# A change to a kernel

A Trainium2 kernel in raw Bass. Each change is traced through the code before it is run; then its result is given, and at the end why.

## The inputs

The reference program's inputs, by name, type and shape:

~~~text
x: float32 [2, 1024, 2048]
ctx_4096: float32 [2, 2048, 2048]
g_xattn: float32 [1]
g_ffn: float32 [1]
L0_xattn_x1_scale: float32 [1]
L0_xattn_x1_zp: float32 [1]
L0_xattn_x2_scale: float32 [1]
L0_xattn_x2_zp: float32 [1]
L0_ffn_route_w: float32 [8, 2048]
L0_ffn_A: float32 [8, 16, 2048]
L0_ffn_Bw: float32 [8, 2048, 16]
~~~

## The kernel

This version passes the check below. Parts that the changes do not touch are left out, as marked.

~~~python
from contextlib import ExitStack
import numpy as np
import concourse.bass as bass
from concourse import mybir
P = 128
B, M, D = 2, 1024, 2048
CTX = 2048
E, R = 8, 16
ER = E * R
TB = M // P
T = B * TB
KC = D // P
NW = 512
NB = D // NW
PIECES = 4
PK = KC // PIECES
WC = ER + E
GK = KC // 4
# ... lines 19 to 22 left out
TINY = 1e-30
G = 4
# ... lines 25 to 35 stand in the diff
def build(nc, x, ctx, g_x, g_f, x1_scale, x1_zp, x2_scale, x2_zp, route_w, A, Bw, out):
    f32, bf16, f16 = mybir.dt.float32, mybir.dt.bfloat16, mybir.dt.float16
# ... lines 38 to 47 left out
    with st:
# ... lines 49 to 52 left out
        def sem(name):
            return st.enter_context(nc.semaphore(name))
        s_x_loaded = [sem("x_loaded0"), sem("x_loaded1"), sem("x_loaded2"), sem("x_loaded3")]
# ... lines 56 to 59 left out
        s_b_loaded = sem("b_loaded")
        s_stored = [sem("stored0"), sem("stored1"), sem("stored2"), sem("stored3")]
# ... lines 62 to 64 left out
        s_idf_made = sem("idf_made")
# ... lines 66 to 68 left out
        s_eid_ready = sem("eid_ready")
# ... lines 70 to 80 left out
        s_cd_done = sem("cd_done")
        s_kdd_done = sem("kdd_done")
# ... lines 83 to 90 stand in the diff
        s_r_high = sem("r_high")
        s_a_low = sem("a_low")
        s_r_low = sem("r_low")
        s_b_permuted = sem("b_permuted")
        s_b_turned = sem("b_turned")
        s_b_raw = sem("b_raw")
# ... lines 97 to 105 left out
        s_bn1_done = sem("bn1_done")
        s_stats1 = sem("stats1")
# ... lines 108 to 111 left out
        s_affine1 = sem("affine1")
        s_q1_ready = sem("q1_ready")
# ... lines 114 to 120 stand in the diff
        s_bn2_done = sem("bn2_done")
        s_stats2 = sem("stats2")
# ... lines 123 to 126 left out
        s_y_ready = sem("y_ready")
        s_y_turned = sem("y_turned")
        s_y_high = sem("y_high")
        s_y_split = sem("y_split")
        s_yhi_made = sem("yhi_made")
        s_yf_made = sem("yf_made")
        s_ylo_made = sem("ylo_made")
        s_yhiT_loaded = sem("yhiT_loaded")
        s_yloT_loaded = sem("yloT_loaded")
# ... lines 136 to 162 left out
        c8 = sb("c8", [P, 3, PIECES, PK * NW], i8)
# ... lines 164 to 170 left out
        WT = sb("WT", [P, KC, 2 * WC], f16)
# ... lines 172 to 186 left out
        idf = sb("idf", [P, P], f32)
# ... lines 188 to 192 left out
        diag = pick
        diag8 = sb("diag8", [E, E], f32)
# ... lines 195 to 208 left out
        bn1 = sb("bn1", [P, 2, NB, 6], f32)
        bn2 = sb("bn2", [P, G, NB, 6], f32)
        mv1 = sb("mv1", [P, T, 2], f32)
# ... lines 212 to 219 left out
        wmax = sb("wmax", [P, 3], f32)
        rmax = sb("rmax", [E, 3], f32)
# ... lines 222 to 225 left out
        turn = [bank("turn0"), bank("turn1")]
        turnb = [t[:, :].bitcast(bf16) for t in turn]
        hp = bank("hp")
        wp = bank("wp")
# ... lines 230 to 232 left out
        a_nat = b_nat = c8f[1]
        b_raw = b_nat
        r_nat, b_perm = xs[0:E, 4, :], xs[:, 4, :]
        ynq = yn[:, :, :].rearrange("p a n -> p (a n)").bitcast(bf16)
        early = [yT[:, :, :, :].rearrange("p a k m -> p (a k m)").bitcast(f32), y[:, :], stage[:, 0, :], stage[:, 1, :]]
        def xcol(t, c0, c1):
            return xs[:, HOME[t], c0:c1] if HOME[t] < 5 else c8f[HOME[t] - 5][:, c0:c1]
        def q1T(t):
            if t in (2, 3):
                return ynq[:, (t - 2) * D:(t - 1) * D].rearrange("p (k m) -> p k m", k=KC)
            return qa[:, t % 2, :, :]
# ... lines 244 to 253 left out
        def in_q2(piece):
            nb, q = piece // PIECES % NB, piece % PIECES
# ... lines 256 to 262 stand in the diff
                return s_b_raw, 3 + b
            return s_y_split, 4 * YP[t] + 3 + b
        block_ = st.enter_context(nc.Block())
        @block_.sync
        def _(sp):
            def load_x(t):
                sp.dma_start(xcol(t, 0, D), x_t[t]).then_inc(s_x_loaded[t % 4], 16)
            def load_ctx(piece):
                b, nb, q = piece // EARLY, piece // PIECES % NB, piece % PIECES
                emptied = piece - 4 if piece < EARLY + 2 else piece - 2
                if piece in (EARLY, EARLY + 1):
                    emptied = piece - 2
                if emptied >= 0:
                    sp.wait_ge(s_ctx_affine, emptied + 1)
                sp.dma_start(place(piece).rearrange("p (c n) -> p c n", c=PK),
                             ctx_k[b, :, q * PK:(q + 1) * PK, nb * NW:(nb + 1) * NW]).then_inc(landed(piece)[0], 16)
            def load_x_after(t, gone):
                sp.wait_ge(s_stored[gone % 4], 16 * (gone // 4 + 1))
                load_x(t)
            def store(t):
# ... lines 283 to 297 stand in the diff
            load_ctx(0)
            load_ctx(1)
            load_ctx(2)
# ... lines 301 to 312 left out
            sp.wait_ge(s_a_turned, 4)
            sp.dma_start(b_nat.rearrange("p (e j r) -> p e (j r)", e=E, r=R),
                         B_v.rearrange("p e j r -> p e (j r)")).then_inc(s_b_loaded, 16)
            load_ctx(16)
            load_ctx(17)
# ... lines 318 to 341 stand in the diff
                        sp.wait_ge(s_ctx_ready, EARLY + 2 * (nb + 1))
                        sp.wait_ge(s_ctx_ready_act, 2 * (nb + 1))
                        load_x(t + 2)
# ... lines 345 to 360 stand in the diff
                sp.wait_ge(s_outp_read, NB * (T - 1) + 2 * (half + 1))
                sp.dma_start(out_t[T - 1][:, half * D // 2:(half + 1) * D // 2],
                             xcol(T - 1, half * D // 2, (half + 1) * D // 2)).then_inc(s_half_stored, 16)
# ... lines 364 to 367 left out
        def _(pool):
# ... lines 369 to 407 left out
            def widen_ctx(piece):
                if piece >= EARLY:
                    pool.wait_ge(s_main_done, UNIT[TB - 1, piece // PIECES % NB] + 1)
                pool.wait_ge(s_ctx_affine, piece + 1)
                pool.tensor_copy(in_q2(piece), c8_of(piece)).then_inc(s_ctx_ready, 1)
            def widen_x(t):
                pool.wait_ge(s_affine1, t + 1)
                pool.wait_ge(s_q1_seen, t)
                if t <= QD:
                    pool.wait_ge(s_q1T_turned, 2 * t)
                else:
# ... lines 419 to 436 stand in the diff
            second_norm(2)
            second_norm(3)
            first_norm(5)
# ... lines 440 to 461 left out
        def _(act):
# ... lines 463 to 466 left out
            def affine_ctx(piece):
                act.wait_ge(landed(piece)[0], landed(piece)[1])
                if 4 <= piece < EARLY + PIECES:
                    act.wait_ge(s_ctx_ready, piece - 3)
# ... lines 471 to 477 stand in the diff
                   .then_inc(s_ctx_affine, 1)
            def widen_ctx(piece):
                act.wait_ge(s_main_done, UNIT[TB - 1, piece // PIECES % NB] + 1)
                act.wait_ge(s_ctx_affine, piece + 1)
                act.activation(in_q2(piece), c8_of(piece), ACT.Copy).then_inc(s_ctx_ready_act, 1)
            def affine_x(t):
                act.wait_ge(s_norm1, t + 1)
                if t:
# ... lines 486 to 504 stand in the diff
                    act.wait_ge(s_y_turned, 4 * t)
                act.activation(y[:, :], xcol(t, 0, D), ACT.Identity, bias=sc2[:, t, 2:3], scale=sc2[:, t, 1:2])\
                   .then_inc(s_y_ready, 1)
            def norm_group(g):
# ... lines 509 to 515 stand in the diff
                act.wait_ge(s_y_turned, 4 * YP[t] + g + 1)
                if g == 0 and t:
                    act.wait_ge(s_h_done, t)
                act.activation(yT[:, 0, GK * g:GK * (g + 1), :].rearrange("p k m -> p (k m)"), turn[g % 2][:, :],
# ... lines 520 to 534 stand in the diff
                act.wait_ge(s_h_done, t + 1)
                act.activation(hs[:, :], hp[:, WC:2 * WC], ACT.Copy).then_inc(s_hs_done, 1)
            def take_wh(t):
                act.wait_ge(s_wh_turned, t + 1)
                act.activation(whT[:, :, :].rearrange("p a m -> p (a m)"), wph[:, 0:2 * P], ACT.Copy)\
                   .then_inc(s_whT_ready, 1)
# ... lines 541 to 545 left out
            affine_x(1)
            affine_ctx(2)
            affine_ctx(3)
            affine_x(2)
# ... lines 550 to 643 stand in the diff
                    widen_ctx(EARLY + 2 * PIECES + 2)
                    widen_ctx(EARLY + 2 * PIECES + 3)
            take_h(T - 2)
# ... lines 647 to 653 left out
            high_part(T - 1, 2)
            high_part(T - 1, 3)
            take_h(T - 1)
# ... lines 657 to 662 stand in the diff
            dve.reciprocal(inv[:, :], par[:, 0:2]).then_inc(s_inv_done, 1)
            dve.tensor_scalar(zpc[:, :], par[:, 2:4], ZC, None, ALU.subtract).then_inc(s_zpc_ready, 1)
            dve.tensor_scalar(dz[:, :], par[:, 2:4], -1.0, ZC, ALU.mult, ALU.add).then_inc(s_dz_done, 1)
            dve.tensor_scalar(nz[:, :], par[:, 2:4], ZC, None, ALU.not_equal).then_inc(s_nz_done, 1)
            dve.wait_ge(s_inv_done, 1)
# ... lines 668 to 680 stand in the diff
            dve.tensor_tensor(cc[:, :], c12[:, 0:1], th[:, 0:1], ALU.mult).then_inc(s_cc_done, 1)
            dve.wait_ge(s_cc_done, 1)
            dve.wait_ge(s_dz_done, 1)
            dve.tensor_scalar(cd[:, :], dz[:, :], cc[:, :], None, ALU.mult).then_inc(s_cd_done, 1)
# ... lines 685 to 695 left out
            def take_q1T(t):
                for half in range(2):
                    dve.wait_ge(s_q1T_turned, 2 * t + half + 1)
                    dve.tensor_copy(q1T(t)[:, half * KC // 2:(half + 1) * KC // 2, :].rearrange("p k m -> p (k m)"),
                                    turnb[half]).then_inc(s_q1T_dve, 1)
            def scale_of(dst, src, step):
                dve.tensor_reduce(dst[:, 0:1], src, AX.X, ALU.max, apply_absolute_value=True).then_inc(step, 1)
                dve.wait_ge(step, 1)
                dve.tensor_scalar(dst[:, 1:2], dst[:, 0:1], 1.0 / WS, TINY, ALU.mult, ALU.max).then_inc(step, 1)
# ... lines 705 to 715 stand in the diff
                dve.tensor_scalar(wsc[:, 1:2], bmax[:, 1:2], wsc[:, 0:1], None, ALU.mult).then_inc(s_wsc_step, 1)
                dve.tensor_scalar(rsc[:, :], rmax[:, 1:2], 1.0 / YS, None, ALU.mult).then_inc(s_wsc_step, 1)
                dve.wait_ge(s_wsc_step, 3)
                dve.tensor_scalar(diag[:, :], idf[:, :], wsc[:, 1:2], None, ALU.mult).then_inc(s_diag_ready, 1)
# ... lines 720 to 727 left out
            def see_q1(t):
                with dve.If(other_zp != 0):
                    row_sums(t)
                    dve.sem_inc(s_passed, 1)
                    dve.nop()
                dve.sem_inc(s_q1_seen, 1)
# ... lines 734 to 746 left out
            def tile_terms(t):
                with dve.If(other_zp != 0):
                    row_sums(t)
                    for nb in range(NB):
                        add_terms(t, nb)
                    dve.sem_inc(s_passed, 1)
                    dve.nop()
                dve.sem_inc(s_q1_seen, 1)
            def add_main(t, nb):
                c0, c1 = nb * NW, (nb + 1) * NW
                n = UNIT[t, nb]
                dve.wait_ge(s_main_done, n + 1)
                dve.scalar_tensor_tensor(out=xcol(t, c0, c1), in0=mainp[n % 2][:, :], scalar=cc[:, :],
                                         in1=xcol(t, c0, c1), op0=ALU.mult, op1=ALU.add).then_inc(s_main_added, 1)
                dve.wait_ge(s_main_added, n + 1)
                dve.bn_stats(bn2[:, t % G, nb, :], xcol(t, c0, c1)).then_inc(s_bn2_done, 1)
            def stats2_sum(t):
                dve.wait_ge(s_bn2_done, UNIT[t, NB - 1] + 1)
                dve.bn_aggr(mv2[:, t, :], bn2[:, t % G, :, :].rearrange("p a b -> p (a b)")).then_inc(s_stats2, 1)
            def low_part(t, g):
                dve.wait_ge(s_y_high, 4 * YP[t] + g + 1)
                span = slice(GK * g, GK * (g + 1))
# ... lines 769 to 777 stand in the diff
                dve.wait_ge(s_hs_done, n)
                dve.tensor_tensor(hl[:, :], hp[:, 0:WC], hs[:, :], ALU.add).then_inc(s_h_read, 1)
                dve.wait_ge(s_h_read, n)
                dve.tensor_tensor(hl[:, :], hl[:, :], wscale[:, :], ALU.mult).then_inc(s_hl_done, 1)
# ... lines 782 to 804 left out
                dve.scalar_tensor_tensor(out=whs[:, 1, :], in0=wh[:, :], scalar=am[:, 2:3], in1=whs[:, 0, :],
                                         op0=ALU.mult, op1=ALU.subtract).then_inc(s_wh_ready, 1)
                dve.wait_ge(s_tsc_done, n)
            def add_experts(t, g):
                dve.wait_ge(s_out_done, NB * t + g + 1)
# ... lines 810 to 823 stand in the diff
            widen_x(2)
            see_q1(2)
            take_q1T(2)
# ... lines 827 to 879 stand in the diff
            dve.wait_ge(s_scales_spread, 1)
# ... lines 881 to 942 stand in the diff
                gate(t - 2)
                add_main(t, 0)
                low_rows(t - 1)
                add_main(t, 1)
                add_experts(t - 2, 0)
                add_experts(t - 2, 1)
                add_main(t, 2)
                add_experts(t - 2, 2)
# ... lines 951 to 956 stand in the diff
            add_experts(T - 2, 1)
            add_experts(T - 2, 2)
            add_experts(T - 2, 3)
# ... lines 960 to 965 left out
        def _(pe):
# ... lines 967 to 978 left out
            def turn_q1(t):
                pe.wait_ge(s_q1_ready, t + 1)
                for half in range(2):
                    wait_turn("q", t, half)
                    for k in range(KC // 2):
                        c = half * KC // 2 + k
                        last = pe.transpose(turnb[half][:, k * P:(k + 1) * P], q1[:, c * P:(c + 1) * P], idb[:, :])
# ... lines 986 to 1006 stand in the diff
                if c == 0:
# ... lines 1008 to 1012 left out
                for j in range(4):
                    last = pe.transpose(turn[c % 2][:, j * P:(j + 1) * P], bj[:, 4 * c + j], idf[:, :])
# ... lines 1015 to 1027 left out
            def column_sums(t, blocks):
                with pe.If(other_zp != 0):
                    for nb in blocks:
# ... lines 1031 to 1034 left out
                        for k in range(KC):
                            last = pe.matmul(wp[:, :], onesb[:, :], q2[:, nb, k, :], start=(k == 0), stop=(k == KC - 1))
# ... lines 1037 to 1040 left out
            def unit(t, nb, between):
                n = UNIT[t, nb]
# ... lines 1043 to 1052 stand in the diff
                    pe.wait_ge(s_main_added, n - 1)
                for run in range(4):
                    if t in (0, TB):
                        wait_piece(t // TB, nb, run)
                    for k in range(4 * run, 4 * run + 4):
                        last = pe.matmul(mainp[n % 2][:, :], q1T(t)[:, k, :], q2[:, nb, k, :],
                                         start=(k == 0), stop=(k == KC - 1))
                    if run == 3:
# ... lines 1061 to 1071 stand in the diff
                    pe.wait_ge(s_y_split, 4 * YP[t] + g - 1)
                for k in range(GK):
                    c = GK * g + k
                    last = pe.transpose(turn[g % 2][:, k * P:(k + 1) * P], y[:, c * P:(c + 1) * P], idf[:, :])
# ... lines 1076 to 1082 left out
            def h_group(t, g):
                if g == 0 and t:
                    pe.wait_ge(s_h_read, t)
                pe.wait_ge(s_y_split, 4 * YP[t] + g + 1)
                for c in range(GK * g, GK * (g + 1)):
                    h_high(c)
                    last = h_low(c)
                if g == 3:
# ... lines 1091 to 1100 stand in the diff
            def turn_wh(t):
                pe.wait_ge(s_wh_ready, t + 1)
                for part in range(2):
                    last = pe.transpose(wph[:, part * P:(part + 1) * P], whs[:, part, :], idh[:, :])
                last.then_inc(s_wh_turned, 1)
            def expert_product(t, g):
# ... lines 1107 to 1117 left out
            def plain(run):
# ... lines 1119 to 1122 left out
            def in_10(run):
                if run == 2:
                    turn_q1(2)
            def in_21(run):
# ... lines 1127 to 1220 stand in the diff
            unit(4, 2, in_42)
            unit(4, 3, in_43)
            column_sums(5, range(NB))
# ... lines 1224 to 1230 stand in the diff
                        turn_wh(t - 2)
                    if run == 3:
                        expert_product(t - 2, 0)
                def unit2(run):
                    if run in (1, 3):
                        expert_product(t - 2, (run + 1) // 2)
# ... lines 1237 to 1251 stand in the diff
                expert_product(T - 2, g)
            turn_y(T - 1, 0)
            turn_y(T - 1, 1)
# ... lines 1255 to 1278 left out
~~~

## The check

Each version is built for the chip and then run in the instruction-level simulator with its race detector on. The run must end, and the outputs must be finite and agree with the reference within bounds. A version can fail by a data race, a semaphore race, a deadlock, NaN or inf, wrong values, a read of memory that it has not written, or a refusal by the build. The simulator fills memory that was never written with NaN and refuses most reads of bytes that still belong to an earlier tile.

## Change 1, to the kernel above

~~~diff
--- before.py
+++ after.py
@@ -25,11 +25,12 @@
 RAMP = [(0, 0), (1, 0), (2, 0), (0, 1), (1, 1), (2, 1), (3, 0), (3, 1),
         (0, 2), (1, 2), (2, 2), (3, 2), (0, 3), (1, 3), (2, 3), (3, 3)]
 UNIT = {u: i for i, u in enumerate(RAMP + [(t, nb) for t in range(G, T) for nb in range(NB)])}
-QD = G + 1
-YP = {0: 0, 1: 1, 2: 2, 3: 3, T - 1: 4}
-TURNS = [("q", 0), ("q", 1), ("q", 2), ("q", 3), ("a", 0), ("b", 0), ("q", 4), ("y", 0), ("y", 1), ("y", 2), ("y", 3),
-         ("y", T - 1)]
-HOME = [7, 0, 1, 2, 3, 4, 0, 1, 2, 3, 4, 6, 7, 0, 1, 2]
+QD = TB + 1
+YD = 6
+YP = {0: 0, 1: 1, 2: 2, 3: 3, 4: 4, 5: 5, T - 1: YD}
+TURNS = [("q", 0), ("q", 1), ("q", 2), ("q", 3), ("a", 0), ("b", 0), ("q", 4), ("y", 0), ("y", 1), ("y", 2), ("q", 5),
+         ("y", 3), ("y", 4), ("q", 6), ("y", 5), ("q", 7), ("q", 8), ("y", T - 1)]
+HOME = [0, 7, 1, 2, 3, 4, 0, 1, 2, 3, 4, 6, 7, 0, 1, 2]
 EARLY = NB * PIECES
 LATE = EARLY + 3 * PIECES
 PIECE_COUNT = B * EARLY
@@ -83,8 +84,8 @@
         s_wmax_step = sem("wmax_step")
         s_rmax_step = sem("rmax_step")
         s_bmax_step = sem("bmax_step")
-        s_a_scale = sem("a_scale")
-        s_r_scale = sem("r_scale")
+        s_a_scaled = sem("a_scaled")
+        s_r_scaled = sem("r_scaled")
         s_a_turned = sem("a_turned")
         s_r_turned = sem("r_turned")
         s_a_high = sem("a_high")
@@ -114,7 +115,6 @@
         s_q1_seen = sem("q1_seen")
         s_q1T_turned = sem("q1T_turned")
         s_q1T_dve = sem("q1T_dve")
-        s_q1T_act = sem("q1T_act")
         s_q1T_loaded = sem("q1T_loaded")
         s_main_done = sem("main_done")
         s_main_added = sem("main_added")
@@ -256,7 +256,7 @@
             return q2[:, nb, q * PK:(q + 1) * PK, :].rearrange("p k n -> p (k n)")
         def turn_free(kind, t, b):
             if kind == "q":
-                return (s_q1T_dve, 2 * t + b + 1) if t < 3 else (s_q1T_act, 2 * (t - 3) + b + 1)
+                return s_q1T_dve, 2 * t + b + 1
             if kind == "a":
                 return s_a_low, 3 + b
             if kind == "b":
@@ -283,15 +283,15 @@
                 sp.wait_ge(s_outp_read, NB * (t + 1))
                 sp.dma_start(out_t[t], xcol(t, 0, D)).then_inc(s_stored[t % 4], 16)
             def flip_q1(t):
-                sp.wait_ge(s_main_done, UNIT[(1 if t == QD else t - 2), NB - 1] + 1)
+                sp.wait_ge(s_main_done, UNIT[t - 2, NB - 1] + 1)
                 sp.wait_ge(s_q1_ready, t + 1)
                 sp.dma_start_transpose(q1T(t), q1[:, :]).then_inc(s_q1T_loaded, 16)
             def flip_high(t):
                 sp.wait_ge(s_h_done, t)
-                sp.wait_ge(s_yhi_made, t - G + 1)
+                sp.wait_ge(s_yhi_made, t - YD + 1)
                 sp.dma_start_transpose(yT[:, 0, :, :], yn[:, 0, :]).then_inc(s_yhiT_loaded, 16)
             def flip_low(t):
-                sp.wait_ge(s_ylo_made, t - G + 1)
+                sp.wait_ge(s_ylo_made, t - YD + 1)
                 sp.dma_start_transpose(yT[:, 1, :, :], yn[:, 1, :]).then_inc(s_yloT_loaded, 16)
             load_x(0)
             load_x(1)
@@ -318,24 +318,24 @@
             sp.wait_ge(s_b_turned, 4)
             load_x(5)
             load_ctx(18)
-            flip_q1(5)
             load_ctx(19)
             store(0)
+            load_x_after(6, 0)
             load_ctx(20)
+            store(1)
             load_ctx(21)
-            store(1)
-            load_x_after(6, 1)
-            flip_high(4)
-            load_ctx(22)
             store(2)
             load_x_after(7, 2)
-            flip_low(4)
+            load_ctx(22)
             load_ctx(23)
-            flip_q1(6)
+            store(3)
+            load_x_after(8, 3)
             load_ctx(24)
-            store(3)
-            late = {6: (25, 26, 27), 7: (28, 29, 30, 31)}
-            for t in range(6, T):
+            load_ctx(25)
+            load_ctx(26)
+            load_ctx(27)
+            store(4)
+            for t in range(7, T):
                 if t + 2 < T:
                     if HOME[t + 2] >= 5:
                         nb = HOME[t + 2] - 5
@@ -345,16 +345,14 @@
                     else:
                         load_x_after(t + 2, [u for u in range(t) if HOME[u] == HOME[t + 2]][-1])
                 flip_high(t - 1)
-                pieces = late.get(t, ())
-                for piece in pieces[0:1]:
-                    load_ctx(piece)
+                if t == TB - 1:
+                    load_ctx(LATE)
                 flip_low(t - 1)
-                for piece in pieces[1:2]:
-                    load_ctx(piece)
-                if t + 1 < T:
+                if t == TB - 1:
+                    for piece in range(LATE + 1, LATE + 4):
+                        load_ctx(piece)
+                if t + 1 in range(QD, T):
                     flip_q1(t + 1)
-                for piece in pieces[2:]:
-                    load_ctx(piece)
                 store(t - 2)
             store(T - 2)
             for half in range(2):
@@ -419,18 +417,17 @@
                     pool.wait_ge(s_q1T_loaded, 16 * (t - QD))
                 pool.tensor_copy(q1[:, :], x8[:, :]).then_inc(s_q1_ready, 1)
             first_norm(0)
+            first_norm(1)
             widen_ctx(0)
-            first_norm(1)
             widen_ctx(1)
             widen_ctx(2)
             first_norm(2)
             for piece in range(3, 8):
                 widen_ctx(piece)
             first_norm(3)
-            for piece in range(8, 15):
+            for piece in range(8, 16):
                 widen_ctx(piece)
             first_norm(4)
-            widen_ctx(15)
             second_norm(0)
             widen_x(4)
             second_norm(1)
@@ -471,7 +468,7 @@
                 if piece == EARLY + PIECES:
                     act.wait_ge(s_weights_ready, 1)
                 if piece == EARLY + 2 * PIECES:
-                    act.wait_ge(s_stored[0], 16)
+                    act.wait_ge(s_stored[1], 16)
                 if piece == LATE:
                     act.wait_ge(s_ctx_ready, EARLY + 2)
                 act.activation(c8_of(piece), place(piece), ACT.Identity, bias=zpc[:, 1:2], scale=inv[:, 1:2])\
@@ -486,19 +483,6 @@
                     act.wait_ge(s_q1_ready, t)
                 act.activation(x8[:, :], xcol(t, 0, D), ACT.Identity, bias=sc1[:, t, 2:3], scale=sc1[:, t, 1:2])\
                    .then_inc(s_affine1, 1)
-            def take_q1T(t):
-                for half in range(2):
-                    act.wait_ge(s_q1T_turned, 2 * t + half + 1)
-                    act.activation(q1T(t)[:, half * KC // 2:(half + 1) * KC // 2, :].rearrange("p k m -> p (k m)"),
-                                   turnb[half], ACT.Copy).then_inc(s_q1T_act, 1)
-            def a_high(c):
-                act.wait_ge(s_a_turned, c + 1)
-                act.activation(WT[:, GK * c:GK * (c + 1), 0:ER], turn[c % 2][:, :].rearrange("p (k m) -> p k m", k=GK),
-                               ACT.Copy).then_inc(s_a_high, 1)
-            def take_b(c):
-                act.wait_ge(s_b_turned, c + 1)
-                act.activation(b_raw.rearrange("e (p j) -> e j p", j=KC)[:, 4 * c:4 * c + 4, :],
-                               turn[c % 2][:, :].rearrange("e (j p) -> e j p", j=4), ACT.Copy).then_inc(s_b_raw, 1)
             def norm_rows(t):
                 act.wait_ge(s_norm2, t + 1)
                 if t:
@@ -509,7 +493,7 @@
                 c0, c1 = g * GK * P, (g + 1) * GK * P
                 if g == 0:
                     act.wait_ge(s_norm2, T)
-                    act.wait_ge(s_ylo_made, T - 1 - G)
+                    act.wait_ge(s_ylo_made, T - 1 - YD)
                 act.activation(y[:, c0:c1], xcol(T - 1, c0, c1), ACT.Identity, bias=sc2[:, T - 1, 2:3],
                                scale=sc2[:, T - 1, 1:2]).then_inc(s_y_ready, 1)
             def high_part(t, g):
@@ -520,15 +504,15 @@
                                ACT.Copy).then_inc(s_y_high, 1)
             def norm_split(t):
                 act.wait_ge(s_norm2, t + 1)
-                if t == G:
+                if t == YD:
                     act.wait_ge(s_main_done, UNIT[G - 1, NB - 1] + 1)
-                    act.wait_ge(s_y_turned, 4 * G)
+                    act.wait_ge(s_y_turned, 4 * YD)
                 else:
-                    act.wait_ge(s_yhiT_loaded, 16 * (t - G))
+                    act.wait_ge(s_yhiT_loaded, 16 * (t - YD))
                 act.activation(yn[:, 0, :], xcol(t, 0, D), ACT.Identity, bias=sc2[:, t, 2:3], scale=sc2[:, t, 1:2])\
                    .then_inc(s_yhi_made, 1)
-                if t > G:
-                    act.wait_ge(s_ylo_made, t - G)
+                if t > YD:
+                    act.wait_ge(s_ylo_made, t - YD)
                 act.activation(y[:, :], xcol(t, 0, D), ACT.Identity, bias=sc2[:, t, 2:3], scale=sc2[:, t, 1:2])\
                    .then_inc(s_yf_made, 1)
             def take_h(t):
@@ -550,94 +534,84 @@
             for piece in range(4, 9):
                 affine_ctx(piece)
             affine_x(3)
-            affine_ctx(9)
-            affine_ctx(10)
-            take_q1T(3)
-            affine_ctx(11)
-            affine_ctx(12)
-            a_high(0)
-            a_high(1)
-            affine_ctx(13)
-            a_high(2)
-            a_high(3)
+            for piece in range(9, 16):
+                affine_ctx(piece)
+            act.wait_ge(s_b_loaded, 16)
             act.wait_ge(s_r_turned, 1)
-            act.activation(WT[:, :, ER:WC], wp[:, 0:KC * E].rearrange("p (k m) -> p k m", k=KC),
-                           ACT.Copy).then_inc(s_r_high, 1)
-            affine_ctx(14)
-            affine_ctx(15)
-            act.wait_ge(s_b_loaded, 16)
             act.activation(b_perm.rearrange("p (j e r) -> p e j r", e=E, r=R),
                            b_nat.rearrange("p (e j r) -> p e j r", e=E, r=R), ACT.Copy).then_inc(s_b_permuted, 1)
-            take_b(0)
             affine_x(4)
-            take_b(1)
-            take_b(2)
-            take_b(3)
             norm_rows(0)
+            affine_ctx(16)
             act.wait_ge(s_consts, 4)
             act.wait_ge(s_bmax_step, 3)
             act.activation(BT[:, 0, :], b_raw, ACT.Identity, bias=zero[:, :], scale=bmax[:, 2:3]).then_inc(s_b_high, 1)
-            act.wait_ge(s_main_done, UNIT[0, NB - 1] + 1)
-            take_q1T(4)
             for g in range(4):
                 high_part(0, g)
             norm_rows(1)
-            affine_ctx(16)
             take_h(0)
+            affine_ctx(17)
             high_part(1, 0)
             high_part(1, 1)
-            affine_x(5)
             high_part(1, 2)
+            take_wh(0)
             high_part(1, 3)
             norm_rows(2)
-            affine_ctx(17)
-            take_wh(0)
             take_h(1)
-            affine_ctx(18)
+            affine_x(5)
             high_part(2, 0)
             high_part(2, 1)
-            affine_ctx(19)
+            affine_ctx(18)
             high_part(2, 2)
+            take_wh(1)
             high_part(2, 3)
             norm_rows(3)
             take_h(2)
-            take_wh(1)
-            affine_ctx(20)
+            affine_ctx(19)
             high_part(3, 0)
             high_part(3, 1)
+            take_wh(2)
             high_part(3, 2)
+            high_part(3, 3)
+            norm_rows(4)
+            take_h(3)
+            affine_x(6)
+            affine_ctx(20)
+            high_part(4, 0)
+            take_wh(3)
+            high_part(4, 1)
+            high_part(4, 2)
+            high_part(4, 3)
             affine_ctx(21)
-            high_part(3, 3)
-            take_wh(2)
-            take_h(3)
-            norm_split(4)
             affine_ctx(22)
-            take_wh(3)
-            affine_x(6)
             affine_ctx(23)
+            take_h(4)
+            norm_rows(5)
             affine_ctx(24)
-            for t in range(6, T):
+            affine_x(7)
+            take_wh(4)
+            for g in range(4):
+                high_part(5, g)
+            affine_ctx(25)
+            affine_ctx(26)
+            for t in range(7, T):
                 take_h(t - 2)
                 if t == TB:
                     widen_ctx(LATE + 2)
                     widen_ctx(LATE + 3)
                 norm_split(t - 1)
                 if t == TB - 1:
+                    affine_ctx(27)
                     widen_ctx(EARLY + 2)
                     widen_ctx(EARLY + 3)
                 if t + 1 < T:
                     affine_x(t + 1)
-                if t == 6:
-                    affine_ctx(25)
                 if t == TB - 1:
                     affine_ctx(LATE)
                     affine_ctx(LATE + 1)
                     widen_ctx(EARLY + PIECES + 2)
                     widen_ctx(EARLY + PIECES + 3)
                 take_wh(t - 2)
-                if t == 6:
-                    affine_ctx(26)
-                    affine_ctx(27)
                 if t == TB - 1:
                     affine_ctx(LATE + 2)
                     affine_ctx(LATE + 3)
@@ -657,6 +631,13 @@
             take_wh(T - 1)
         @block_.vector
         def _(dve):
+            def stats1(t):
+                dve.wait_ge(s_x_loaded[t % 4], 16 * (t // 4 + 1))
+                for nb in range(NB):
+                    dve.bn_stats(bn1[:, t % 2, nb, :], xcol(t, nb * NW, (nb + 1) * NW)).then_inc(s_bn1_done, 1)
+                dve.wait_ge(s_bn1_done, NB * (t + 1))
+                dve.bn_aggr(mv1[:, t, :], bn1[:, t % 2, :, :].rearrange("p a b -> p (a b)")).then_inc(s_stats1, 1)
+            stats1(0)
             dve.wait_ge(s_par_spread, 1)
             dve.tensor_copy(par[:, 0:6], outp[0][:, 0:6]).then_inc(s_par_copied, 1)
             dve.wait_ge(s_par_copied, 1)
@@ -668,13 +649,7 @@
             dve.tensor_scalar(ninv[:, :], inv[:, 0:1], -1.0, None, ALU.mult).then_inc(s_par_ready, 1)
             dve.wait_ge(s_nz_done, 1)
             dve.tensor_tensor(flag[:, :], nz[:, 0:1], nz[:, 1:2], ALU.add).then_inc(s_flag_ready, 1)
-            def stats1(t):
-                dve.wait_ge(s_x_loaded[t % 4], 16 * (t // 4 + 1))
-                for nb in range(NB):
-                    dve.bn_stats(bn1[:, t % 2, nb, :], xcol(t, nb * NW, (nb + 1) * NW)).then_inc(s_bn1_done, 1)
-                dve.wait_ge(s_bn1_done, NB * (t + 1))
-                dve.bn_aggr(mv1[:, t, :], bn1[:, t % 2, :, :].rearrange("p a b -> p (a b)")).then_inc(s_stats1, 1)
-            stats1(0)
+            stats1(1)
             dve.wait_ge(s_tanh_done, 1)
             dve.tensor_tensor(c12[:, 0:1], par[:, 0:1], par[:, 1:2], ALU.mult).then_inc(s_s12_done, 1)
             dve.wait_ge(s_s12_done, 1)
@@ -705,11 +680,23 @@
                 dve.wait_ge(step, 2)
                 dve.reciprocal(dst[:, 2:3], dst[:, 1:2]).then_inc(step, 1)
                 dve.wait_ge(step, 3)
-            def a_low(c):
+            def take_a(c):
+                dve.wait_ge(s_a_turned, c + 1)
+                at_c = turn[c % 2][:, :].rearrange("p (k m) -> p k m", k=GK)
+                high = WT[:, GK * c:GK * (c + 1), 0:ER]
+                dve.tensor_copy(high, at_c).then_inc(s_a_high, 1)
                 dve.wait_ge(s_a_high, c + 1)
-                dve.tensor_tensor(WT[:, GK * c:GK * (c + 1), WC:WC + ER],
-                                  turn[c % 2][:, :].rearrange("p (k m) -> p k m", k=GK),
-                                  WT[:, GK * c:GK * (c + 1), 0:ER], ALU.subtract).then_inc(s_a_low, 1)
+                dve.tensor_tensor(WT[:, GK * c:GK * (c + 1), WC:WC + ER], at_c, high, ALU.subtract).then_inc(s_a_low, 1)
+            def take_router():
+                dve.wait_ge(s_r_turned, 1)
+                at_r = wp[:, 0:KC * E].rearrange("p (k m) -> p k m", k=KC)
+                dve.tensor_copy(WT[:, :, ER:WC], at_r).then_inc(s_r_high, 1)
+                dve.wait_ge(s_r_high, 1)
+                dve.tensor_tensor(WT[:, :, WC + ER:2 * WC], at_r, WT[:, :, ER:WC], ALU.subtract).then_inc(s_r_low, 1)
+            def take_b(c):
+                dve.wait_ge(s_b_turned, c + 1)
+                dve.tensor_copy(b_raw.rearrange("e (p j) -> e j p", j=KC)[:, 4 * c:4 * c + 4, :],
+                                turn[c % 2][:, :].rearrange("e (j p) -> e j p", j=4)).then_inc(s_b_raw, 1)
             def spread_scales():
                 dve.tensor_scalar(wsc[:, 0:1], wmax[:, 1:2], 1.0 / YS, None, ALU.mult).then_inc(s_wsc_step, 1)
                 dve.wait_ge(s_wsc_step, 1)
@@ -769,9 +756,9 @@
                 dve.tensor_tensor(yT[:, 1, span, :].rearrange("p k m -> p (k m)"), turn[g % 2][:, :],
                                   yT[:, 0, span, :].rearrange("p k m -> p (k m)"), ALU.subtract).then_inc(s_y_split, 1)
             def low_rows(t):
-                dve.wait_ge(s_yf_made, t - G + 1)
-                if t > G:
-                    dve.wait_ge(s_yloT_loaded, 16 * (t - G))
+                dve.wait_ge(s_yf_made, t - YD + 1)
+                if t > YD:
+                    dve.wait_ge(s_yloT_loaded, 16 * (t - YD))
                 dve.tensor_tensor(yn[:, 1, :], y[:, :], yn[:, 0, :], ALU.subtract).then_inc(s_ylo_made, 1)
             def gate(t):
                 n = t + 1
@@ -810,14 +797,13 @@
                 dve.scalar_tensor_tensor(out=xcol(t, g * NW, (g + 1) * NW), in0=outp[g % 2][:, :],
                                          scalar=tsc[:, t:t + 1], in1=xcol(t, g * NW, (g + 1) * NW),
                                          op0=ALU.mult, op1=ALU.add).then_inc(s_outp_read, 1)
-            stats1(1)
             widen_x(0)
+            see_q1(0)
             take_q1T(0)
-            see_q1(0)
             widen_x(1)
             see_q1(1)
+            stats1(2)
             unit_terms(0, 0)
-            stats1(2)
             take_q1T(1)
             add_main(0, 0)
             unit_terms(1, 0)
@@ -827,53 +813,54 @@
             add_main(1, 0)
             unit_terms(2, 0)
             add_main(2, 0)
+            stats1(3)
             unit_terms(0, 1)
             add_main(0, 1)
-            stats1(3)
             unit_terms(1, 1)
             add_main(1, 1)
             unit_terms(2, 1)
             widen_x(3)
             see_q1(3)
+            take_q1T(3)
             add_main(2, 1)
             unit_terms(3, 0)
             add_main(3, 0)
             unit_terms(3, 1)
             dve.wait_ge(s_a_loaded, 16)
             scale_of(wmax, a_nat, s_wmax_step)
-            dve.wait_ge(s_idf_made, 1)
-            dve.wait_ge(s_eid_ready, 1)
-            dve.tensor_scalar(diag[:, :], idf[:, :], wmax[:, 2:3], None, ALU.mult).then_inc(s_a_scale, 1)
+            dve.tensor_scalar(a_nat, a_nat, wmax[:, 2:3], None, ALU.mult).then_inc(s_a_scaled, 1)
             add_main(3, 1)
             unit_terms(0, 2)
             dve.wait_ge(s_r_loaded, 16)
             scale_of(rmax, r_nat, s_rmax_step)
-            dve.tensor_scalar(diag8[:, :], idf[0:E, 0:E], rmax[:, 2:3], None, ALU.mult).then_inc(s_r_scale, 1)
+            dve.tensor_scalar(r_nat, r_nat, rmax[:, 2:3], None, ALU.mult).then_inc(s_r_scaled, 1)
             add_main(0, 2)
             unit_terms(1, 2)
-            a_low(0)
-            a_low(1)
+            for c in range(4):
+                take_a(c)
             add_main(1, 2)
             unit_terms(2, 2)
-            a_low(2)
-            a_low(3)
+            take_router()
             add_main(2, 2)
-            dve.wait_ge(s_r_high, 1)
-            dve.tensor_tensor(WT[:, :, WC + ER:2 * WC], wp[:, 0:KC * E].rearrange("p (k m) -> p k m", k=KC),
-                              WT[:, :, ER:WC], ALU.subtract).then_inc(s_r_low, 1)
             unit_terms(3, 2)
             add_main(3, 2)
+            stats1(4)
             unit_terms(0, 3)
-            stats1(4)
             add_main(0, 3)
             stats2_sum(0)
+            take_b(0)
             unit_terms(1, 3)
+            take_b(1)
             add_main(1, 3)
             stats2_sum(1)
+            take_b(2)
             unit_terms(2, 3)
-            dve.wait_ge(s_b_raw, 4)
+            take_b(3)
             scale_of(bmax, b_raw, s_bmax_step)
+            dve.wait_ge(s_idf_made, 1)
+            dve.wait_ge(s_eid_ready, 1)
             spread_scales()
+            take_q1T(4)
             add_main(2, 3)
             stats2_sum(2)
             unit_terms(3, 3)
@@ -881,62 +868,84 @@
             dve.tensor_copy(wscale[:, :], outp[0][:, 0:WC]).then_inc(s_wscale_ready, 1)
             low_part(0, 0)
             low_part(0, 1)
+            low_part(0, 2)
             add_main(3, 3)
             stats2_sum(3)
+            low_part(0, 3)
             dve.wait_ge(s_b_high, 1)
             dve.scalar_tensor_tensor(out=BT[:, 1, :], in0=b_raw, scalar=bmax[:, 2:3], in1=BT[:, 0, :],
                                      op0=ALU.mult, op1=ALU.subtract).then_inc(s_weights_ready, 1)
             dve.wait_ge(s_wscale_ready, 1)
             tile_terms(4)
-            low_part(0, 2)
-            low_part(0, 3)
             gate(0)
-            add_main(4, 0)
             low_part(1, 0)
             low_part(1, 1)
-            stats1(5)
+            add_main(4, 0)
             low_part(1, 2)
             low_part(1, 3)
+            stats1(5)
             add_main(4, 1)
             add_experts(0, 0)
             gate(1)
+            add_experts(0, 1)
             low_part(2, 0)
-            add_experts(0, 1)
+            add_experts(0, 2)
             low_part(2, 1)
-            add_experts(0, 2)
+            add_experts(0, 3)
             low_part(2, 2)
-            add_experts(0, 3)
+            add_main(4, 2)
             low_part(2, 3)
-            add_main(4, 2)
+            take_q1T(5)
+            add_experts(1, 0)
             gate(2)
-            add_experts(1, 0)
-            low_part(3, 0)
             add_experts(1, 1)
-            low_part(3, 1)
-            add_experts(1, 2)
-            low_part(3, 2)
-            add_experts(1, 3)
             add_main(4, 3)
             stats2_sum(4)
             tile_terms(5)
+            add_experts(1, 2)
+            low_part(3, 0)
+            add_experts(1, 3)
+            low_part(3, 1)
+            low_part(3, 2)
             low_part(3, 3)
             add_experts(2, 0)
+            add_main(5, 0)
+            add_experts(2, 1)
+            stats1(6)
             gate(3)
-            add_experts(2, 1)
             add_experts(2, 2)
-            add_main(5, 0)
             add_experts(2, 3)
-            low_rows(4)
             add_main(5, 1)
+            low_part(4, 0)
+            low_part(4, 1)
             add_experts(3, 0)
+            low_part(4, 2)
             add_experts(3, 1)
-            stats1(6)
+            low_part(4, 3)
+            add_main(5, 2)
             add_experts(3, 2)
             add_experts(3, 3)
-            add_main(5, 2)
+            take_q1T(6)
             add_main(5, 3)
             stats2_sum(5)
-            for t in range(6, T):
+            tile_terms(6)
+            gate(4)
+            stats1(7)
+            add_main(6, 0)
+            low_part(5, 0)
+            low_part(5, 1)
+            add_main(6, 1)
+            add_experts(4, 0)
+            low_part(5, 2)
+            low_part(5, 3)
+            add_experts(4, 1)
+            add_main(6, 2)
+            add_experts(4, 2)
+            add_experts(4, 3)
+            take_q1T(7)
+            add_main(6, 3)
+            stats2_sum(6)
+            for t in range(7, T):
                 tile_terms(t)
                 if t + 1 < T:
                     stats1(t + 1)
@@ -951,6 +960,8 @@
                 add_experts(t - 2, 3)
                 if t == T - 1:
                     gate(T - 2)
+                if t + 1 < QD:
+                    take_q1T(t + 1)
                 add_main(t, 3)
                 stats2_sum(t)
             add_experts(T - 2, 0)
@@ -986,21 +997,19 @@
                     last.then_inc(s_q1T_turned, 1)
             def turn_a(c):
                 if c == 0:
-                    pe.wait_ge(s_a_scale, 1)
+                    pe.wait_ge(s_a_scaled, 1)
                 if c < 2:
                     wait_turn("a", 0, c)
                 else:
                     pe.wait_ge(s_a_low, c - 1)
                 for k in range(GK):
-                    last = pe.matmul(turn[c % 2][:, k * P:(k + 1) * P],
-                                     a_nat[:, (GK * c + k) * P:(GK * c + k + 1) * P], diag[:, :],
-                                     start=True, stop=True)
+                    last = pe.transpose(turn[c % 2][:, k * P:(k + 1) * P],
+                                        a_nat[:, (GK * c + k) * P:(GK * c + k + 1) * P], idf[:, :])
                 last.then_inc(s_a_turned, 1)
             def turn_router():
-                pe.wait_ge(s_r_scale, 1)
+                pe.wait_ge(s_r_scaled, 1)
                 for k in range(KC):
-                    last = pe.matmul(wp[:, k * E:(k + 1) * E], r_nat[:, k * P:(k + 1) * P], diag8[:, :],
-                                     start=True, stop=True)
+                    last = pe.transpose(wp[:, k * E:(k + 1) * E], r_nat[:, k * P:(k + 1) * P], idf[0:E, 0:E])
                 last.then_inc(s_r_turned, 1)
             def turn_b(c):
                 bj = b_perm.rearrange("p (j m) -> p j m", m=ER)
@@ -1043,10 +1052,8 @@
                 if t < G:
                     column_sums(t, (nb,))
                 if nb == 0:
-                    if t < 3:
+                    if t < QD:
                         pe.wait_ge(s_q1T_dve, 2 * (t + 1))
-                    elif t < QD:
-                        pe.wait_ge(s_q1T_act, 2 * (t - 2))
                     else:
                         pe.wait_ge(s_q1T_loaded, 16 * (t - QD + 1))
                 if n >= 2:
@@ -1061,11 +1068,11 @@
                         last.then_inc(s_main_done, 1)
                     between(run)
             def turn_y(t, g):
-                if t < G:
+                if t < YD:
                     if g == 0:
                         pe.wait_ge(s_y_ready, t + 1)
                 else:
-                    pe.wait_ge(s_y_ready, G + g + 1)
+                    pe.wait_ge(s_y_ready, YD + g + 1)
                 if g < 2:
                     wait_turn("y", t, g)
                 else:
@@ -1091,10 +1098,10 @@
                     last.then_inc(s_h_done, 1)
             def h_rows(t):
                 pe.wait_ge(s_h_read, t)
-                pe.wait_ge(s_yhiT_loaded, 16 * (t - G + 1))
+                pe.wait_ge(s_yhiT_loaded, 16 * (t - YD + 1))
                 for c in range(KC):
                     h_high(c)
-                pe.wait_ge(s_yloT_loaded, 16 * (t - G + 1))
+                pe.wait_ge(s_yloT_loaded, 16 * (t - YD + 1))
                 for c in range(KC):
                     last = h_low(c)
                 last.then_inc(s_h_done, 1)
@@ -1127,94 +1134,112 @@
                 if run == 2:
                     turn_q1(3)
             def in_12(run):
-                if run != 2:
-                    turn_a(min(run, 2))
+                turn_a(run)
             def in_22(run):
                 if run == 1:
-                    turn_a(3)
-                if run == 3:
                     turn_router()
             def in_03(run):
-                if run == 2:
+                if run == 3:
                     turn_b(0)
             def in_13(run):
-                if run in (0, 2):
+                if run in (1, 3):
                     turn_b(1 + run // 2)
             def in_23(run):
-                if run == 0:
+                if run == 1:
                     turn_b(3)
-                if run == 3:
+                if run == 2:
                     turn_q1(4)
             def in_33(run):
                 if run == 0:
                     spread_scales()
-                if run in (1, 2):
-                    turn_y(0, run - 1)
+                turn_y(0, run)
+                if run >= 2:
+                    h_group(0, run - 2)
             ramp = {(0, 0): in_00, (1, 0): in_10, (2, 1): in_21, (1, 2): in_12, (2, 2): in_22, (0, 3): in_03,
                     (1, 3): in_13, (2, 3): in_23, (3, 3): in_33}
             turn_q1(0)
             for t, nb in RAMP:
                 unit(t, nb, ramp.get((t, nb), plain))
             def in_40(run):
-                if run == 0:
-                    turn_y(0, 2)
-                    turn_y(0, 3)
-                    h_group(0, 0)
+                if run < 2:
+                    h_group(0, run + 2)
+                else:
+                    turn_y(1, run - 2)
+                if run == 3:
+                    h_group(1, 0)
+            def in_41(run):
                 if run == 1:
-                    h_group(0, 1)
-                    h_group(0, 2)
-                    h_group(0, 3)
-                if run >= 2:
-                    turn_y(1, run - 2)
-            def in_41(run):
+                    turn_wh(0)
                 if run < 2:
                     turn_y(1, run + 2)
-                if run >= 1:
-                    h_group(1, run - 1)
-                if run == 2:
-                    turn_wh(0)
+                if run >= 2:
+                    expert_product(0, run - 2)
+                if run < 3:
+                    h_group(1, run + 1)
+            def in_42(run):
+                if run < 2:
+                    expert_product(0, run + 2)
                 if run == 3:
-                    h_group(1, 3)
-                    expert_product(0, 0)
-            def in_42(run):
-                if run < 3:
-                    expert_product(0, run + 1)
+                    turn_wh(1)
                 turn_y(2, run)
                 if run >= 2:
                     h_group(2, run - 2)
             def in_43(run):
                 if run == 0:
-                    h_group(2, 2)
-                    h_group(2, 3)
-                    turn_wh(1)
-                if run >= 1:
-                    turn_y(3, run - 1)
+                    turn_q1(5)
+                else:
                     expert_product(1, run - 1)
+                if run < 2:
+                    h_group(2, run + 2)
                 if run == 3:
-                    expert_product(1, 3)
+                    turn_y(3, 0)
             def in_50(run):
                 if run == 0:
-                    turn_y(3, 3)
-                    h_group(3, 0)
+                    expert_product(1, 3)
+                if run == 1:
                     turn_wh(2)
-                if run == 1:
-                    h_group(3, 1)
-                    h_group(3, 2)
-                    expert_product(2, 0)
-                if run == 2:
-                    h_group(3, 3)
+                if run < 3:
+                    turn_y(3, run + 1)
+                if run >= 1:
+                    h_group(3, run - 1)
                 if run >= 2:
-                    expert_product(2, run - 1)
+                    expert_product(2, run - 2)
             def in_51(run):
                 if run == 0:
-                    expert_product(2, 3)
+                    h_group(3, 3)
+                if run < 2:
+                    expert_product(2, run + 2)
+                if run == 3:
+                    turn_y(4, 0)
+            def in_52(run):
+                if run == 0:
+                    turn_wh(3)
+                else:
+                    expert_product(3, run - 1)
+                if run < 3:
+                    turn_y(4, run + 1)
+            def in_53(run):
+                if run == 0:
+                    expert_product(3, 3)
+                if run == 3:
+                    turn_q1(6)
+            def in_61(run):
+                if run == 1:
+                    turn_wh(4)
+                if run == 3:
+                    expert_product(4, 0)
+                if run >= 1:
+                    turn_y(5, run - 1)
+            def in_62(run):
+                if run == 0:
+                    turn_y(5, 3)
+                if run in (1, 3):
+                    expert_product(4, (run + 1) // 2)
+            def in_63(run):
+                if run == 1:
+                    expert_product(4, 3)
                 if run == 2:
-                    turn_wh(3)
-                if run == 3:
-                    expert_product(3, 0)
-            def in_52(run):
-                if run < 3:
-                    expert_product(3, run + 1)
+                    turn_q1(7)
             column_sums(4, range(NB))
             unit(4, 0, in_40)
             unit(4, 1, in_41)
@@ -1224,7 +1249,14 @@
             unit(5, 0, in_50)
             unit(5, 1, in_51)
             unit(5, 2, in_52)
-            unit(5, 3, plain)
+            unit(5, 3, in_53)
+            for g in range(4):
+                h_group(4, g)
+            column_sums(6, range(NB))
+            unit(6, 0, plain)
+            unit(6, 1, in_61)
+            unit(6, 2, in_62)
+            unit(6, 3, in_63)
             def slot(t):
                 def unit1(run):
                     if run == 1:
@@ -1237,15 +1269,21 @@
                 def unit3(run):
                     if run == 1:
                         expert_product(t - 2, 3)
+                    if run == 2 and t + 1 < QD:
+                        turn_q1(t + 1)
                     if run == 2 and t == T - 1:
                         h_rows(T - 2)
+                if t - 2 < YD:
+                    for g in range(4):
+                        h_group(t - 2, g)
+                else:
+                    h_rows(t - 2)
                 column_sums(t, range(NB))
-                h_rows(t - 2)
                 unit(t, 0, plain)
                 unit(t, 1, unit1)
                 unit(t, 2, unit2)
                 unit(t, 3, unit3)
-            for t in range(6, T):
+            for t in range(7, T):
                 slot(t)
             turn_wh(T - 2)
             for g in range(4):
~~~

### Trace

1. Hunks in order, without judgement.
- Constants: `QD = TB + 1` = 9, `YD = 6`, longer `YP` and `TURNS`, and `HOME[0]`, `HOME[1]` swapped to 0 and 7.
- Semaphores: `s_a_scaled` and `s_r_scaled` renamed, `s_q1T_act` gone. `turn_free("q")` always names `s_q1T_dve`.
- sync: `flip_q1`, `flip_high` and `flip_low` use the new thresholds; stores and context loads are reordered; the loop starts at 7.
- pool: `first_norm(1)` moves before `widen_ctx(0)`, and `widen_ctx(15)` before `first_norm(4)`.
- act: `take_q1T`, `a_high`, `take_b` and the router copy are removed; piece 24 waits on `s_stored[1]`; `norm_split` uses `YD`; the schedule is rewritten.
- vector: `stats1(0)` moves first; `take_a`, `take_router` and `take_b` are added; A and the router are scaled in place; the schedule is rewritten and `dve.wait_ge(s_b_raw, 4)` is dropped.
- tensor: `turn_a` and `turn_router` become transposes; tiles 5 to 8 are turned on PE; y4 and y5 go through `turn_y`/`h_group`.

2. Does the `TURNS` order equal PE's issue order? PE gives q2 in `in_10`, q3 in (2,1), a in `in_12`, b in `in_03`/`in_13`/`in_23`, then q4 at `in_23` run 2. It goes on with y0 (`in_33`), y1 (`in_40`, `in_41`), y2 (`in_42`), q5 (`in_43` run 0), y3, y4 (`in_51`, `in_52`), q6 (`in_53`), y5, q7 (`in_63`), q8 (slot 7, `t + 1 < QD`) and y15. This is the list.

3. Is `qa` overwritten too early? `take_q1T(4)` lost ACT's wait on `UNIT[0, 3]`. DVE has already run `add_main(0, 3)`, whose `dve.wait_ge(s_main_done, n + 1)` is 13, so all readers of q1T(0) are done. `take_q1T(5)` follows `add_main(1, 3)`, 6 follows `add_main(4, 3)`, 7 follows `add_main(5, 3)`, and 8 follows `add_main(6, 3)`. `flip_q1(9)` waits for `UNIT[7, 3] + 1`. Closed. For q1 itself, `widen_x(9)` waits for 18 turned halves, which are tiles 0 to 8, and `widen_x(10)` waits for 16 on `s_q1T_loaded`, which is flip 9.

4. y counts. `norm_rows` runs for 0 to 5 (6 increments), so `turn_y(15, g)` waits for `YD + g + 1` = 7 to 10. `norm_split(6)` waits for `s_y_turned` 24, and `main_done` 16 frees `yn` from q1T(2) and q1T(3). `norm_group(0)` waits for `s_ylo_made` 9, which are tiles 6 to 14. `high_part(15, 0)` waits for 25 turns, after 24 for six tiles. `norm_split(7)` overwrites `yn[:, 0]`, which `low_rows(6)` reads; the preceding `take_h(6)` waits for `s_h_done` 7, which needs `flip_low(6)` and so `low_rows(6)`. Closed.

5. x homes. x1 is now in `c8f[2]`, and piece 24 waits for `s_stored[1]` 16. Could store(5) meet that wait? Its `s_outp_read` 24 needs `take_wh(5)`, which ACT issues after `affine_ctx(24)`, so no. x6 reuses home 0 after store(0), x7 home 1 after store(2), x8 home 2 after store(3). At t=7, x9 takes home 3 after store(4), with `s_stored[0]` at 32; at t=8, x10 takes home 4 after store(5). All match.

6. Cycles. sync: `load_ctx(20)` stands behind store(0), which needs `add_experts(0, 3)`; ACT reaches `affine_ctx(20)` after `take_h(3)`, and DVE reaches those experts earlier without it. `load_ctx(24)` stands behind store(3); DVE issues `add_experts(3, 3)` before `add_main(5, 3)`, and it needs ACT only up to `high_part(4, 3)` and `take_wh(3)`, which precede `affine_ctx(24)`. `turn_q1(6)` waits for `s_y_split` 19 and 20, from `low_part(4, 2)` and `low_part(4, 3)`, before `take_q1T(6)`. `turn_q1(5)` needs pool's `widen_x(5)` before `second_norm(4)`, because DVE places `take_q1T(5)` before `add_main(4, 3)`. Pool's lines after `first_norm(5)` are left out, so that order is not settled here. No cycle shows in printed lines.

7. A and router on DVE. `scale_of(wmax, ...)` ends with `dve.wait_ge(step, 3)`, so the in-place scale reads a finished reciprocal. PE waits for `s_a_scaled`. `take_a` copies, then waits for `s_a_high` c+1 before the subtract reads `high`. `take_router` likewise waits for `s_r_high`. The PE transposes now use `idf` before the moved DVE wait on `s_idf_made`; PE's own wait, if any, is in left-out lines, so this stays open.

8. B on DVE. `take_b(c)` waits for `s_b_turned`, then writes a strided quarter of `b_raw` and increments `s_b_raw`. DVE order is `take_b(2)`, `unit_terms(2, 3)`, `take_b(3)`, then `scale_of(bmax, b_raw, s_bmax_step)`. What orders the copies before the reduce? `scale_of` opens with `dve.tensor_reduce(dst[:, 0:1], src, AX.X, ...)`; its waits on `step` come only after that. `take_b` ends at its `.then_inc(s_b_raw, 1)`. The removed line `dve.wait_ge(s_b_raw, 4)` was the only printed DVE wait on this semaphore.

9. Could an indirect chain cover it? By the printed `turn_a` pattern, PE's `turn_b(3)` reuses bank 1 after `s_b_raw` 2, so `s_b_turned` 4 would tell DVE about `take_b(0)` and `take_b(1)` at best. `wait_turn` for q4 covers `s_b_raw` 3 and 4, but DVE learns of that only in `take_q1T(4)`, after `scale_of` and `spread_scales()`. Nothing covers `take_b(3)`, the instruction immediately before the reduce.

10. Does queue order on the engine suffice? The Trainium skill's VectorE page says that the pipeline drain does not make a same-engine read-after-write safe, and it measured stale reads of the tail that the previous op had just written. The kernel follows that rule elsewhere: `dve.wait_ge(s_main_added, n + 1)` before `bn_stats`, and the `s_a_high` wait in `take_a`. So the reduce over all of `b_raw` reads SBUF bytes whose write is not ordered with it.

11. Weighing. The unordered pair `take_b(3)` → `tensor_reduce` of `b_raw` is on every schedule, with no instruction between them. A pool-order deadlock and an unordered `idf` are possible only through left-out lines. The forecast is a data race on `b_raw`, in `c8f[1]`, reported when the reduce reads it.

Verdict before the run: it fails with a data race (chance of passing: 6 in 100).

### Result

The version failed with a data race.

~~~text
RaceCondition: Single-core race (core 0)
READ(c8) without proper synchronization with prior op WRITE(c8) which is DVE instruction #99, but this READ is only synchronized with DVE instructions through #97.
Prior Instruction I-1419 : DVE TensorCopy wait:S[b_turned]>=3 out=[dt.float32@c8_set+2056:[[6144, 128], [1, 4], [16, 128]]] in=[dt.float32@turn0_set:[[512, 128], [1, 512]]]  update:S[b_raw]++1
Current Instruction I-1433 : DVE TensorReduce out=[dt.float32@bmax_set:[[3, 128], [1, 1]]] in=[dt.float32@c8_set+2048:[[6144, 128], [1, 2048]]] op=AluOpType.max axis=AxisListType.X apply_absolute_value=True  update:S[bmax_step]++1
~~~

## Trying a fix

Step 8 found this fault. The message's prior write, I-1419 waiting for `b_turned` 3, is `take_b(2)`, DVE #99; the reduce I-1433 is synchronized only through #97. `take_b(3)` is equally unordered, so the wait must count all four copies. `take_a` and `take_router` already wait.

~~~diff
--- before.py
+++ after.py
@@ -857,4 +857,5 @@
             unit_terms(2, 3)
             take_b(3)
+            dve.wait_ge(s_b_raw, 4)
             scale_of(bmax, b_raw, s_bmax_step)
             dve.wait_ge(s_idf_made, 1)
~~~

`take_b` increments `s_b_raw` once per call, and all four calls stand before the new wait, so 4 is reachable without another engine's later work and covers every byte the reduce reads. ACT's read of `b_raw` follows through `s_bmax_step`. What remains is the rewritten schedule after this point: the order of `widen_x(5)` and `second_norm(4)` rests on left-out lines. A hidden second fault is possible but less likely than a pass. Chance of passing: 77 in 100.

The patched version passed the check.

The run confirms that the one wait clears the reported race and that no second fault shows behind it, the Pool order that the forecast left open included; the patched version was not run on a chip. The patch cures the fault. It restores one line that the change removed; the copies that the change took off ACT stay on DVE.

## Why change 1 failed

The rule that decides the case comes from the message and the code: program order on DVE does not count as completion, so a read of bytes that an earlier DVE instruction wrote needs a wait or an explicit drain that orders the write before it. The wait may be on the write's own semaphore or on the increment of a DVE compute instruction issued after the write: `stats2_sum(1)` waits on `s_bn2_done` for a `bn_stats` issued after `take_b(1)`, which agrees with the message naming `take_b(2)` and not an earlier copy. Before the change the copies ran on ACT, and `dve.wait_ge(s_b_raw, 4)` stood before the reduce.

Chip harm is unclear. The skill's VectorE page says that the drain does not make a same-engine read-after-write safe, but it measured a read of a freshly written tail and found that one intervening DVE op removes it; `take_b(3)` lies between the named pair. `take_b(3)` to the reduce has none, yet its last-written elements lie late in the reduce's order. That case is not run.

The trace in hindsight. The forecast of the trace was right, and by the real cause. Steps 8 to 10 decided it. Step 11 put `take_b(3)` forward, while the message reports `take_b(2)` first; step 9's "`take_b(0)` and `take_b(1)` at best" already leaves both uncovered.

Step 9 took the wait inside `turn_b(3)` from `turn_a`'s pattern, since those lines are left out. Steps 6 and 7 left open the Pool order around `widen_x(5)` and the PE reads of `idf`; the patched version keeps both orders and passes, which settles them for the simulator alone.

To carry over. When a producer moves onto its consumer's engine and the cross-engine wait is deleted with the move, check that some wait, direct or through a chain, or an explicit drain before the consumer still covers the producer's last write; VectorE program order does not replace it.
